# A change to a kernel

A Trainium2 kernel in Tile. Each change is traced through the code before it is run; then its result is given, and at the end why.

## The inputs

The reference program's inputs, by name, type and shape:

~~~text
x: float32 [32, 256, 256]
ctx_1024: float32 [32, 256, 256]
mask_1x1xSxS2_ik0: int32 [1, 1, 256, 256]
L0_attn_Wqa: float32 [256, 64]
L0_attn_Wqb: float32 [64, 256]
L0_attn_Wkva: float32 [256, 32]
L0_attn_Wkvb: float32 [32, 128]
L0_attn_Wout: float32 [256, 256]
L0_attn_bout: float32 [256]
L0_xattn_wq: float32 [256, 256]
L0_xattn_bq: float32 [256]
L0_xattn_wk: float32 [256, 256]
L0_xattn_bk: float32 [256]
L0_xattn_wv: float32 [256, 256]
L0_xattn_bv: float32 [256]
L0_xattn_wo: float32 [256, 256]
L0_xattn_bo: float32 [256]
L0_ffn_w1: float32 [1024, 256]
L0_ffn_b1: float32 [1024]
L0_ffn_w2: float32 [256, 1024]
L0_ffn_b2: float32 [256]
~~~

## The kernel

This version passes the check below.

~~~python
from contextlib import ExitStack
import numpy as np
import concourse.bass as bass
import concourse.tile as tile
from concourse import mybir
from concourse.masks import make_identity
from concourse._compat import with_exitstack
F32 = mybir.dt.float32
F32R = mybir.dt.float32r
BF16 = mybir.dt.bfloat16
F16 = mybir.dt.float16
F8 = mybir.dt.float8e4
I32 = mybir.dt.int32
AF = mybir.ActivationFunctionType
ALU = mybir.AluOpType
AX = mybir.AxisListType
PSUM = bass.MemoryType.PSUM
B, S, E = 32, 256, 256
H, KVH, D = 16, 4, 16
QL, KVL, FF = 64, 32, 1024
P = 128
G = 4
HB = 32
TOK = 2 * S
NI = B * S // TOK
NT = TOK // P
EC = E // P
FC = FF // P
SCALE = D ** -0.5
NEG_CAUSAL = -1.0e30
NEG_MASK = -float(2 ** 32)
LOWEST = -3.0e38
EPS = 1e-5
@with_exitstack
def decoder_layer(
    ctx: ExitStack,
    tc: tile.TileContext,
    x, ctxT, mask,
    w_a, w_q, w_k, w_v, w_out, b_out,
    x_wq, x_bq, x_wk, x_bk, x_wv, x_bv, x_wo, x_bo,
    f_w1, f_b1, f_w2, f_b2,
    cossin, ones2, low, sel,
    out,
):
    nc = tc.nc
    const = ctx.enter_context(tc.tile_pool(name="const", bufs=1))
    act = ctx.enter_context(tc.tile_pool(name="act", bufs=2))
    sm = ctx.enter_context(tc.tile_pool(name="sm", bufs=2))
    p_sc = ctx.enter_context(tc.tile_pool(name="p_sc", bufs=3, space=PSUM))
    p_mm = ctx.enter_context(tc.tile_pool(name="p_mm", bufs=2, space=PSUM))
    def mm_bank(name):
        return p_mm.tile([P, 512], F32, tag="mm", name=name)
    def two_banks(name):
        return p_sc.tile([P, 2, 512], F32, tag="sc", name=name)
    def fetch(t, src):
        nc.sync.dma_start(out=t, in_=src)
        return t
    def load(name, src):
        return fetch(const.tile(list(src.shape), src.dtype, name=name), src)
    def load_x(i):
        xt = act.tile([P, NT, E], F32, tag="x", name=f"x_{i}", bufs=5)
        return fetch(xt, x[i * TOK : (i + 1) * TOK, :].rearrange("(t p) e -> p t e", p=P))
    def load_ctx(i):
        ct = act.tile([P, EC, TOK], F32, tag="ctxT", name=f"ctxT_{i}", bufs=1)
        return fetch(ct, ctxT[:, i * TOK : (i + 1) * TOK].rearrange("(c p) t -> p c t", p=P))
    half = const.tile([P, NT], F32, name="half")
    nc.vector.memset(half, -0.5)
    ident = const.tile([P, P], F32, name="ident")
    make_identity(nc, ident)
    first = load_x(0)
    wa_sb = load("wa_sb", w_a)
    bout_sb = load("bout_sb", b_out)
    wk_f = fetch(sm.tile([P, 2, E], F32, tag="hl", name="wk_f"), w_k)
    wq_f = fetch(sm.tile([P, 2, E], F32, tag="hl", name="wq_f"), w_q)
    cs_sb = load("cs_sb", cossin)
    wv_f = fetch(sm.tile([P, KVH * D], F32, tag="ms", name="wv_f"), w_v)
    low_sb = load("low_sb", low)
    ones2_f = fetch(sm.tile([P, P], F32, tag="ms", name="ones2_f"), ones2)
    sel_f = fetch(act.tile([4 * H, 4, P], F32, tag="oT", name="sel_f"), sel)
    wk_s = const.tile([P, 2, E], F32R, name="wk_s")
    wq_s = [const.tile([P, 2, E], F32R, name=f"wq_{h}") for h in "hl"]
    wv_s = const.tile([P, KVH * D], F32R, name="wv_s")
    ones2_sb = const.tile([P, P], F32R, name="ones2_sb")
    sel_sb = const.tile([4 * H, 4, P], F32R, name="sel_sb")
    causal_qk = const.tile([P, 2, S], BF16, name="causal_qk")
    ident_h = const.tile([P, P], BF16, name="ident_h")
    mb_qk = const.tile([P, 2, S], BF16, name="mb_qk")
    mb_kq = const.tile([P, 2, S], BF16, name="mb_kq")
    keep = const.tile([P, S], F32, name="keep")
    w2_q = const.tile([P, FC, E], F8, name="w2_q")
    b2_q = const.tile([P, E], F16, name="b2_q")
    def latent_weights():
        nc.scalar.copy(wq_s[0], wq_f)
        nc.gpsimd.tensor_tensor(wq_s[1], wq_f, wq_s[0].bitcast(F32), ALU.subtract)
        for w, f in ((wk_s, wk_f), (wv_s, wv_f)):
            hi = sm.tile(list(f.shape), F32R, tag="t", name="hi_w")
            nc.scalar.copy(hi, f)
            nc.vector.scalar_tensor_tensor(w, hi.bitcast(F32), low_sb, f, ALU.mult, ALU.add)
    def score_constants():
        nc.vector.tensor_copy(ones2_sb, ones2_f)
        nc.gpsimd.tensor_copy(sel_sb, sel_f)
        tri_f = sm.tile([P, 2, S], F32, tag="t", name="tri_f")
        nc.gpsimd.memset(tri_f, 0.0)
        for c in range(2):
            nc.gpsimd.affine_select(
                out=tri_f[:, c, :], in_=tri_f[:, c, :], compare_op=ALU.is_ge, fill=NEG_CAUSAL,
                base=c * P, pattern=[[-1, S]], channel_multiplier=1,
            )
        nc.vector.tensor_copy(causal_qk, tri_f)
    def striped(name, shape, n, column):
        tiles = []
        for i in range(n):
            t = const.tile(shape, F32, name=f"{name}_{i}")
            nc.gpsimd.memset(t, 0.0)
            if column is not None:
                nc.gpsimd.memset(t[:, :, :, column : column + 1], 1.0)
            tiles.append(t)
        return tiles
    maxima = striped("maxima", [P, 2, 4, HB], 3, None)
    v_self = striped("v_self", [P, NT, KVH, HB], 1, 1)[0]
    v_cross = striped("v_cross", [P, NT, H, HB], 1, 1)[0]
    mask_t = act.tile([P, 2, 2, S], F32, tag="xn", name="mask_t")
    mask_sb = mask_t[:, 0].bitcast(I32)
    w2_f = [
        act.tile([P, FC // 2, E], F32, tag=tag, name=f"w2_f{h}", bufs=1)
        for h, tag in enumerate(("hq", "xnF"))
    ]
    b2_f = sm.tile([P, E], F32, tag="y16", name="b2_f")
    later = {}
    for name, src in (
        ("xwk", x_wk), ("xbk", x_bk), ("xwv", x_wv), ("xbv", x_bv), ("wout", w_out),
        ("xwq", x_wq), ("xbq", x_bq), ("xwo", x_wo), ("xbo", x_bo), ("w1", f_w1), ("b1", f_b1),
    ):
        later[name] = (const.tile(list(src.shape), src.dtype, name=f"{name}_sb"), src)
    xwk_sb, xbk_sb, xwv_sb, xbv_sb, wout_sb, xwq_sb, xbq_sb, xwo_sb, xbo_sb, w1_sb, b1_sb = (
        t for t, _ in later.values()
    )
    def fetch_later(*names):
        for n in names:
            fetch(*later[n])
    def fetch_mask():
        fetch(mask_sb, mask.rearrange("(c p) k -> p c k", p=P))
    def fetch_w2(h):
        fetch(w2_f[h], f_w2[:, h * FC // 2 : (h + 1) * FC // 2, :])
        if h == 1:
            fetch(b2_f, f_b2)
    def cross_mask():
        nc.vector.tensor_copy(ident_h, ident)
        masked = mask_t[:, 1]
        nc.vector.tensor_scalar(masked, mask_sb, 0.0, None, ALU.is_equal)
        allm = sm.tile([P, 2], F32, tag="ve", name="allm")
        nc.vector.tensor_reduce(allm, masked, AX.X, ALU.min)
        keep_c = sm.tile([P, 2], F32, tag="ve", name="keep_c")
        nc.vector.tensor_scalar(keep_c, allm, -1.0, 1.0, ALU.mult, ALU.add)
        keep_t = act.tile([P, 3, P], F32, tag="oT", name="keep_t")
        nc.vector.memset(keep_t[:, 2], 1.0)
        for c in range(2):
            nc.vector.tensor_scalar(
                masked[:, c, :], masked[:, c, :], keep_c[:, c : c + 1], NEG_MASK,
                ALU.mult, ALU.mult,
            )
            nc.vector.tensor_scalar(
                keep_t[:, c], keep_t[:, 2], keep_c[:, c : c + 1], None, ALU.mult
            )
        nc.vector.tensor_copy(mb_qk, masked)
        return masked, keep_t
    def cross_mask_rows(masked):
        ps = mm_bank("ps_mb")
        for kc in range(2):
            for qc in range(2):
                nc.tensor.transpose(
                    ps[:, kc * S + qc * P : kc * S + (qc + 1) * P],
                    masked[:, qc, kc * P : (kc + 1) * P], ident,
                )
        nc.vector.tensor_copy(mb_kq.rearrange("p c q -> p (c q)"), ps)
    def kept_rows(keep_t):
        ps = mm_bank("ps_keep")
        for c in range(2):
            nc.tensor.matmul(
                ps[:, c * P : (c + 1) * P], keep_t[:, c], ident, start=True, stop=True
            )
        nc.vector.tensor_copy(keep, ps[:, :S])
    def quantized(h):
        nc.vector.tensor_copy(
            w2_q[:, h * FC // 2 : (h + 1) * FC // 2, :], w2_f[h], saturate=False
        )
        if h == 1:
            nc.vector.tensor_copy(b2_q, b2_f)
    class Norm:
        def __init__(self, xin, name):
            self.x, self.name = xin, name
            self.stats = sm.tile([P, NT, 6], F32, tag="stats", name=f"stats_{name}")
            self.mv = sm.tile([P, NT, 2], F32, tag="mv", name=f"mv_{name}")
            self.ve = sm.tile([P, NT], F32, tag="ve", name=f"ve_{name}")
            self.rstd = sm.tile([P, NT], F32, tag="rstd", name=f"rstd_{name}")
            self.xn = act.tile([P, NT, E], F32, tag="xn", name=f"xn_{name}")
        def moments(self, t2):
            two = slice(2 * t2, 2 * t2 + 2)
            for t in range(2 * t2, 2 * t2 + 2):
                nc.vector.bn_stats(self.stats[:, t, :], self.x[:, t, :])
                nc.vector.bn_aggr(self.mv[:, t, :], self.stats[:, t, :])
            nc.gpsimd.tensor_scalar(self.ve[:, two], self.mv[:, two, 1], EPS, None, ALU.add)
            nc.gpsimd.tensor_tensor(self.rstd[:, two], self.ve[:, two], half[:, two], ALU.pow)
        def scaled(self, t2, row):
            two = slice(2 * t2, 2 * t2 + 2)
            for t in range(2 * t2, 2 * t2 + 2):
                nc.vector.tensor_scalar(
                    self.xn[:, t, :], self.x[:, t, :], self.mv[:, t, 0:1],
                    self.rstd[:, t : t + 1], ALU.subtract, ALU.mult,
                )
            if row is not None:
                nc.gpsimd.tensor_tensor(
                    self.x[:, two, :], self.x[:, two, :],
                    row.unsqueeze(1).to_broadcast([P, 2, E]), ALU.add,
                )
    def transposed(xn, xnT, c, name):
        ps = mm_bank(f"ps_T_{name}_{c}")
        for t in range(NT):
            nc.tensor.transpose(ps[:, t * P : (t + 1) * P], xn[:, t, c * P : (c + 1) * P], ident)
        nc.scalar.copy(xnT[:, c, :], ps)
    def spread(job, t, part, e):
        queue = nc.scalar if job.first and e == 1 else nc.sync
        queue.dma_start(out=t, in_=part[e * 64 : (e + 1) * 64])
    def queries(job, c, hl):
        for e in range(2):
            g = 2 * c + e
            t = act.tile([P, TOK], F32R, tag=f"q{g}{job.set}", name=f"q{g}_{job.name}", bufs=1)
            rows = t.bitcast(F32).rearrange("(r s) t -> s r t", s=2)
            for s in range(2):
                spread(job, rows[s], hl[:, s, :].bitcast(F32), e)
            job.q[g] = t
    def keys(job, c, hl):
        for e in range(2):
            g = 2 * c + e
            t = act.tile([P, 2, TOK], F32R, tag=f"k{g}{job.set}", name=f"k{g}_{job.name}", bufs=1)
            rows = t.bitcast(F32).rearrange("(r s) h t -> s r h t", s=2)
            for s in range(2):
                spread(job, rows[s], hl.bitcast(F32), e)
            job.k[g] = [t[:, h, :] for h in range(2)]
    def halves(name):
        return sm.tile([P, 2, TOK], F32R, tag="hl", name=f"hl_{name}")
    def split(name, r):
        hl = halves(name)
        nc.scalar.copy(hl[:, 0, :], r)
        nc.gpsimd.tensor_tensor(hl[:, 1, :], r, hl[:, 0, :].bitcast(F32), ALU.subtract)
        return hl
    def rope(name, parts, a, b, r):
        ps = mm_bank(f"ps_r_{name}")
        for m in range(2):
            for n, w in enumerate(parts):
                nc.tensor.matmul(
                    ps[:, m * S : (m + 1) * S], w[:, m, :], a[:, b * S : (b + 1) * S],
                    start=(n == 0), stop=(n == len(parts) - 1),
                )
        t = sm.tile([P, 2, S], F32, tag="t", name=f"t_{name}")
        nc.vector.tensor_tensor(t, ps.rearrange("p (m s) -> p m s", m=2), cs_sb, ALU.mult)
        nc.gpsimd.tensor_tensor(r[:, b * S : (b + 1) * S], t[:, 0, :], t[:, 1, :], ALU.add)
    def dense_pair(ps, t2, lhs, w, chunks):
        for t in range(2):
            for c in range(chunks):
                o = (2 * t2 + t) * P
                nc.tensor.matmul(
                    ps[:, t * E : (t + 1) * E], lhs[:, c, o : o + P], w[:, c, :],
                    start=(c == 0), stop=(c == chunks - 1),
                )
    class Job:
        def __init__(self, name, n, causal):
            self.name, self.set, self.causal, self.first = name, n % 2, causal, n == 0
            self.q, self.k = {}, {}
            self.num = {}
            self.mx, self.nmT, self.wT = {}, {}, {}
    units = [(g, b) for g in range(G) for b in range(2)]
    turn = [0]
    def row_max(job, u):
        g, b = units[u]
        mx = maxima[turn[0] % len(maxima)]
        turn[0] += 1
        pts = [two_banks(f"s1_{job.name}_{u}_{hp}") for hp in range(2)]
        for c in range(2):
            w = (c + 1) * P if job.causal else S
            for n, k_ in enumerate(job.k[g]):
                for j in range(4):
                    r = j * HB
                    nc.tensor.matmul(
                        pts[j // 2][:, j % 2, c * S : c * S + w],
                        job.q[g][r : r + HB, b * S + c * P : b * S + (c + 1) * P],
                        k_[r : r + HB, b * S : b * S + w],
                        start=(c == 0 and n == 0), stop=(c == 1 and n == 1),
                    )
        m = sm.tile([P, 2, 4], F32, tag="m", name=f"m_{job.name}_{u}")
        for j in range(4):
            for c in range(2):
                w = (c + 1) * P if job.causal else S
                ms = sm.tile([P, S], F32, tag="ms", name=f"ms_{job.name}_{u}_{j}_{c}")
                nc.vector.tensor_tensor_reduce(
                    ms[:, :w], pts[j // 2][:, j % 2, c * S : c * S + w],
                    (causal_qk if job.causal else mb_qk)[:, c, :w],
                    1.0, LOWEST, ALU.add, ALU.max, m[:, c, j : j + 1],
                )
        nc.vector.tensor_scalar(mx.bitcast(F32R)[:, :, :, 0], m, -1.0, None, ALU.mult)
        nc.vector.scalar_tensor_tensor(
            mx[:, :, :, 1], m, -1.0, mx[:, :, :, 0], ALU.mult, ALU.subtract
        )
        job.mx[u] = mx
    def max_rows(job, u):
        mx = job.mx.pop(u)
        ps = mm_bank(f"ps_max_{job.name}_{u}")
        for c in range(2):
            nc.tensor.transpose(
                ps[:, c * P : (c + 1) * P], mx[:, c].rearrange("p j r -> p (j r)"), ident
            )
        nmT = sm.tile([P, S], F32R, tag="nmT", name=f"nmT_{job.name}_{u}")
        nc.scalar.copy(nmT, ps[:, :S])
        job.nmT[u] = nmT
    def weigh(job, u):
        g, b = units[u]
        nmT = job.nmT.pop(u)
        pts = [two_banks(f"s2_{job.name}_{u}_{hp}") for hp in range(2)]
        for c in range(2):
            q0 = c * P if job.causal else 0
            kc = slice(b * S + c * P, b * S + (c + 1) * P)
            for n in range(3):
                for j in range(4):
                    r = j * HB
                    nc.tensor.matmul(
                        pts[j // 2][:, j % 2, c * S : c * S + S - q0],
                        job.k[g][n][r : r + HB, kc] if n < 2 else ones2_sb[r : r + HB, :],
                        job.q[g][r : r + HB, b * S + q0 : (b + 1) * S]
                        if n < 2 else nmT[r : r + HB, q0:S],
                        start=(c == 0 and n == 0), stop=(job.causal and c == 1 and n == 2),
                    )
        n = S + P if job.causal else 2 * S
        job.wT[u] = []
        for hp, pt in enumerate(pts):
            if not job.causal:
                for jj in range(2):
                    nc.tensor.matmul(
                        pt[:, jj, :], ident_h, mb_kq.rearrange("p c x -> p (c x)"),
                        start=False, stop=True,
                    )
            wT = sm.tile([P, 2, 2 * S], F32, tag=f"wT{hp}", name=f"wT_{job.name}_{u}_{hp}")
            nc.scalar.activation(wT[:, :, :n], pt[:, :, :n], AF.Exp, scale=SCALE)
            if job.causal:
                for jj in range(2):
                    o = wT[:, jj, :].rearrange("p (c x) -> p c x", c=4)[:, ::2, :]
                    nc.gpsimd.affine_select(
                        out=o, in_=o, compare_op=ALU.is_ge, fill=0.0, base=0,
                        pattern=[[0, 2], [1, P]], channel_multiplier=-1,
                    )
            job.wT[u].append(wT)
    def values(job, u):
        g, b = units[u]
        av = mm_bank(f"av_{job.name}_{u}")
        wTs = job.wT.pop(u)
        for c in range(2):
            q0 = c * P if job.causal else 0
            for j in range(4):
                head = g if job.causal else 4 * g + j
                nc.tensor.matmul(
                    av[j * HB : (j + 1) * HB, q0:S],
                    job.v[:, 2 * b + c, head, :],
                    wTs[j // 2][:, j % 2, c * S : c * S + S - q0],
                    start=(c == 0), stop=(c == 1),
                )
        if b == 0:
            job.num[g] = sm.tile([P, TOK], F32, tag="num", name=f"num_{job.name}_{g}", bufs=3)
        nc.scalar.copy(job.num[g][:, b * S : (b + 1) * S], av[:, :S])
        if b == 1:
            gather(job, g, job.num.pop(g))
    def gather(job, g, num):
        if g == 0:
            job.oT = act.tile([P, EC, TOK], F32, tag="oT", name=f"oT_{job.name}")
            job.den = sm.tile([2 * H, S], F32, tag="den", name=f"den_{job.name}")
        for b in range(2):
            nc.sync.dma_start(
                out=job.den[b * H + 4 * g : b * H + 4 * g + 4, :],
                in_=num[1::HB, b * S : (b + 1) * S],
            )
        nc.sync.dma_start(
            out=job.oT[g % 2 * 64 : g % 2 * 64 + 64, g // 2, :],
            in_=num.rearrange("(r s) t -> s r t", s=2)[0],
        )
    def invert(job):
        job.rec_f = sm.tile([2 * H, S], F32, tag="rec", name=f"rec_{job.name}", bufs=1)
        nc.vector.reciprocal(job.rec_f, job.den)
        job.rec = sm.tile([4 * H, S], F32R, tag="rechl", name=f"rechl_{job.name}", bufs=1)
        nc.scalar.copy(job.rec[: 2 * H], job.rec_f)
    def lower(job):
        hi = job.rec[: 2 * H].bitcast(F32)
        nc.vector.tensor_tensor(job.rec[2 * H :], job.rec_f, hi, ALU.subtract)
    def divide(job, c):
        ps = mm_bank(f"ps_d_{job.name}_{c}")
        for b in range(2):
            nc.tensor.matmul(
                ps[:, b * S : (b + 1) * S], sel_sb[:, 2 * c + b, :], job.rec,
                start=True, stop=True,
            )
        nc.vector.tensor_tensor(job.oT[:, c, :], ps, job.oT[:, c, :], ALU.mult)
    jobs, steps = [], []
    order = [("a", 0), ("a", 1)]
    for i in range(NI - 2):
        order += [("x", i), ("a", i + 2)]
    order += [("x", NI - 2), ("x", NI - 1)]
    where = {}
    for n, (kind, i) in enumerate(order):
        job = Job(f"{kind}{i}", n, kind == "a")
        where[kind, i] = (8 * n, job)
        steps += [(job, u) for u in range(8)]
    places = {}
    def at(pos, fn):
        places.setdefault(round(2 * pos), []).append(fn)
    def entries(i):
        s0, ja = where["a", i]
        c0, jx = where["x", i]
        st = {}
        tight = i in (0, NI - 1)
        def load():
            st["x"] = first if i == 0 else load_x(i)
        def ln(name, t2, pos, gap):
            def moments():
                if t2 == 0:
                    st["norm"] = Norm(st["x"], f"{name}{i}")
                st["norm"].moments(t2)
            def scaled():
                st["norm"].scaled(t2, {"a": bout_sb, "x": xbo_sb, "f": None}[name])
                if t2 == 1:
                    tag = "xnF" if name == "f" else "xnT"
                    st["xnT"] = act.tile([P, EC, TOK], F32, tag=tag, name=f"xnT_{name}{i}", bufs=1)
            at(pos, moments)
            at(pos + gap, scaled)
        def tr(name, c):
            return lambda: transposed(st["norm"].xn, st["xnT"], c, f"{name}{i}")
        def lat():
            ps = mm_bank(f"ps_lat_{i}")
            for c in range(EC):
                nc.tensor.matmul(
                    ps[: QL + KVL, :], wa_sb[:, c, :], st["xnT"][:, c, :],
                    start=(c == 0), stop=(c == EC - 1),
                )
            hl = halves(f"lat_{i}")
            n = QL + KVL
            nc.scalar.copy(hl[:n, 0, :], ps[:n])
            nc.vector.tensor_tensor(hl[:n, 1, :], ps[:n], hl[:n, 0, :].bitcast(F32), ALU.subtract)
            hl = hl.bitcast(F32)
            st["lq"] = sm.tile([P, TOK], F32R, tag="lq", name=f"lq_{i}", bufs=1)
            st["lk"] = sm.tile([P, TOK], F32R, tag="lk", name=f"lk_{i}", bufs=1)
            for s in range(4):
                nc.sync.dma_start(
                    out=st["lk"].bitcast(F32)[s * KVL : (s + 1) * KVL], in_=hl[QL:n, s % 2, :]
                )
            for s in range(2):
                nc.sync.dma_start(
                    out=st["lq"].bitcast(F32)[s * QL : (s + 1) * QL], in_=hl[:QL, s, :]
                )
        def rotated(kind, c, b):
            def run():
                if b == 0:
                    st["r"] = sm.tile([P, TOK], F32, tag="r", name=f"r{kind}_{i}_{c}")
                parts = [w[:, :, c * P : (c + 1) * P] for w in (wq_s if kind == "q" else [wk_s])]
                rope(f"{kind}{i}_{c}_{b}", parts, st["l" + kind], b, st["r"])
                if b == 1:
                    (keys if kind == "k" else queries)(ja, c, split(f"{kind}{i}_{c}", st["r"]))
            return run
        def value():
            ja.v = v_self
            ps = mm_bank(f"ps_v_{i}")
            for t in range(NT):
                nc.tensor.matmul(
                    ps[:, t * KVH * D : (t + 1) * KVH * D],
                    st["lk"][:, t * P : (t + 1) * P], wv_s, start=True, stop=True,
                )
            nc.scalar.copy(
                ja.v[:, :, :, 0::2],
                ps[:, : NT * KVH * D].rearrange("p (t h d) -> p t h d", t=NT, h=KVH),
            )
        def out_proj(job, w, t2):
            def run():
                ps = mm_bank(f"ps_o_{job.name}_{t2}")
                dense_pair(ps, t2, job.oT, w, EC)
                y = st["x"][:, 2 * t2 : 2 * t2 + 2, :].rearrange("p t e -> p (t e)")
                nc.vector.tensor_tensor(y, ps, y, ALU.add)
            return run
        def ctx_in():
            st["ctx"] = load_ctx(i)
        def xkey(c):
            def run():
                ps = mm_bank(f"ps_xk_{i}_{c}")
                for k in range(EC):
                    nc.tensor.matmul(
                        ps, xwk_sb[:, k, c * P : (c + 1) * P], st["ctx"][:, k, :],
                        start=(k == 0), stop=(k == EC - 1),
                    )
                hl = halves(f"xk{i}_{c}")
                b = xbk_sb[:, c : c + 1]
                nc.scalar.activation(hl[:, 0, :], ps, AF.Identity, bias=b)
                nc.vector.scalar_tensor_tensor(
                    hl[:, 1, :], ps, b, hl[:, 0, :].bitcast(F32), ALU.add, ALU.subtract
                )
                keys(jx, c, hl)
            return run
        def xvalue(t2):
            def run():
                jx.v = v_cross
                ps = mm_bank(f"ps_xv_{i}_{t2}")
                dense_pair(ps, t2, st["ctx"], xwv_sb, EC)
                for t in range(2):
                    nc.vector.tensor_tensor(
                        jx.v[:, 2 * t2 + t, :, 0::2],
                        ps[:, t * E : (t + 1) * E].rearrange("p (h d) -> p h d", h=H),
                        xbv_sb.rearrange("p (h d) -> p h d", h=H), ALU.add,
                    )
            return run
        def xquery(c):
            def run():
                ps = mm_bank(f"ps_xq_{i}_{c}")
                for k in range(EC):
                    nc.tensor.matmul(
                        ps, xwq_sb[:, k, c * P : (c + 1) * P], st["xnT"][:, k, :],
                        start=(k == 0), stop=(k == EC - 1),
                    )
                r = sm.tile([P, TOK], F32, tag="r", name=f"rx_{i}_{c}")
                nc.vector.scalar_tensor_tensor(
                    r.rearrange("p (b s) -> p b s", b=2),
                    ps.rearrange("p (b s) -> p b s", b=2), xbq_sb[:, c : c + 1],
                    keep.unsqueeze(1).to_broadcast([P, 2, S]), ALU.add, ALU.mult,
                )
                queries(jx, c, split(f"xq{i}_{c}", r))
            return run
        def hidden(f):
            def run():
                if f == 0:
                    st["hq"] = act.tile([P, FC, TOK], F8, tag="hq", name=f"hq_{i}", bufs=1)
                ps = mm_bank(f"ps_h_{i}_{f}")
                for c in range(EC):
                    nc.tensor.matmul(
                        ps, w1_sb[:, c, f * P : (f + 1) * P], st["xnT"][:, c, :],
                        start=(c == 0), stop=(c == EC - 1),
                    )
                nc.scalar.activation(
                    st["hq"][:, f, :], ps, AF.Relu, bias=b1_sb[:, f : f + 1], saturate=False
                )
            return run
        def final(t2):
            def run():
                ps = mm_bank(f"ps_y_{i}_{t2}")
                dense_pair(ps, t2, st["hq"], w2_q, FC)
                y16 = sm.tile([P, 2, E], F16, tag="y16", name=f"y16_{i}_{t2}")
                nc.vector.tensor_tensor(
                    y16, ps.rearrange("p (t e) -> p t e", t=2),
                    b2_q.unsqueeze(1).to_broadcast([P, 2, E]), ALU.add,
                )
                y = st["x"][:, 2 * t2 : 2 * t2 + 2, :]
                nc.gpsimd.tensor_tensor(y, y, y16, ALU.add)
                o = i * TOK + 2 * t2 * P
                nc.sync.dma_start(
                    out=out[o : o + 2 * P, :].rearrange("(t p) e -> p t e", p=P), in_=y
                )
            return run
        if i == 0:
            p = dict(load=-16, ln=-11, tr=-9, lat=-8, k0=-7, q0=-6, k1=0, q1=1, v=2)
        elif i == 1:
            p = dict(load=-9, ln=-8, tr=-5.5, lat=-5, k0=-4, q0=-3, k1=-2, q1=-1, v=2.5)
        else:
            p = dict(load=-16, ln=-11, tr=-9, lat=-8, k0=-7, q0=-6, k1=-5, q1=-4, v=-3)
        at(s0 + p["load"], load)
        for c in range(EC):
            ln("a", c, s0 + p["ln"] + c / 2, 1)
            at(s0 + p["tr"] + c / 2, tr("a", c))
            for b in range(2):
                for kind in "kq":
                    at(s0 + p[f"{kind}{c}"] + b / 2, rotated(kind, c, b))
        at(s0 + p["lat"], lat)
        at(s0 + p["v"], value)
        o = s0 + (12.5 if tight else 14)
        at(o - (1 if tight else 2), lambda: invert(ja))
        at(o - (0.5 if tight else 1.5), lambda: lower(ja))
        for t2 in range(2):
            at(o - 0.5 if tight else o - 1 + t2 / 2, lambda c=t2: divide(ja, c))
            at(o + t2 / 2, out_proj(ja, wout_sb, t2))
            ln("x", t2, o + t2 / 2, 0.5 if tight else 1)
        q = o + 2.5 if tight else c0 - 6.5
        for c in range(EC):
            at(o + 2 - tight / 2 + c / 2, tr("x", c))
            at(q + c / 2, xquery(c))
            at(c0 - 5.5 + c / 2, xkey(c))
            at(c0 + 2.5 if i == NI - 1 else c0 - 4.5 + c / 2, xvalue(c))
        at(c0 - 10, ctx_in)
        late = i >= NI - 2
        spots = (17.5, 18.5, 19.5, 20.5, 21.5, 23, 23.5, 25)
        if late:
            spots = [17 + f / 2 for f in range(FC)]
        at(c0 + 12, lambda: invert(jx))
        at(c0 + 12.5, lambda: lower(jx))
        for t2 in range(2):
            at(c0 + 13 + t2 / 2, lambda c=t2: divide(jx, c))
            at(c0 + 14 + t2 / 2, out_proj(jx, xwo_sb, t2))
            ln("f", t2, c0 + 14 + t2 / 2, 1)
            at(c0 + 16 + t2 / 2, tr("f", t2))
            at(c0 + (21 if late else 28.5) + t2 / 2, final(t2))
        for f, p in enumerate(spots):
            at(c0 + p, hidden(f))
    for i in range(NI):
        entries(i)
    at(-8, latent_weights)
    at(-5, score_constants)
    at(-1, fetch_mask)
    at(0.5, lambda: fetch_later("xwk", "xbk", "xwv", "xbv"))
    at(2.5, lambda: fetch_later("wout", "xwq", "xbq", "xwo", "xbo"))
    for h in range(2):
        at(4 + h, lambda h=h: fetch_w2(h))
    at(6, lambda: fetch_later("w1", "b1"))
    found = []
    at(4, lambda: found.extend(cross_mask()))
    at(5, lambda: cross_mask_rows(found[0]))
    at(5.5, lambda: kept_rows(found[1]))
    for h in range(2):
        at(7.5 + h, lambda h=h: quantized(h))
    ctx.enter_context(tc.manual_schedule(engines={mybir.EngineType.PE, mybir.EngineType.SP}))
    n = len(steps)
    for p in range(min(places), max(places) + 1):
        s, b = p // 2, p % 2
        got = lambda lag: steps[s - lag] if s >= 0 and 0 <= s - lag < n else None
        if b == 0:
            if got(0):
                row_max(*got(0))
            if got(1):
                max_rows(*got(1))
        else:
            if got(2):
                weigh(*got(2))
            if got(3):
                values(*got(3))
        for fn in places.get(p, []):
            fn()
def _column(b):
    return np.ascontiguousarray(b.reshape(-1, P).T)
def _chunks(w):
    return np.ascontiguousarray(w.reshape(-1, P, w.shape[1]).transpose(1, 0, 2))
def _swap(w):
    return w.reshape(w.shape[0], -1, 2)[:, :, ::-1].reshape(w.shape)
def _both(w):
    return np.ascontiguousarray(np.stack([w, _swap(w)], axis=1))
def _constants():
    inv = (np.float32(1.0) / np.float32(10000.0) ** (np.arange(0, D, 2, dtype=np.float32) / np.float32(D))).astype(np.float32)
    f = np.outer(np.arange(S, dtype=np.float32), inv).astype(np.float32)
    cs = np.zeros((P // D, D, 2, S), np.float32)
    c, s = np.cos(f).T, np.sin(f).T
    cs[:, 0::2, 0], cs[:, 1::2, 0] = c, c
    cs[:, 0::2, 1], cs[:, 1::2, 1] = -s, s
    sel = np.zeros((2, 2, 2, 8, 2, 2, 8, D), np.float32)
    for b in range(2):
        for c in range(2):
            for h in range(8):
                sel[:, b, c, h, c, b, h] = 1.0
    low = np.zeros((P, 1), np.float32)
    low[2 * KVL :] = -1.0
    ones2 = np.zeros((4, HB, P), np.float32)
    ones2[:, :2] = 1.0
    return {"cossin": cs.reshape(P, 2, S), "ones2": ones2.reshape(P, P), "low": low, "sel": sel.reshape(4 * H, 4, P)}
def _layout(a):
    wkvb = a["L0_attn_Wkvb"].reshape(KVL, KVH, D, 2)
    every = lambda b: np.ascontiguousarray(np.broadcast_to(b, (P, b.shape[0])))
    return {
        "x": a["x"].reshape(B * S, E),
        "ctxT": np.ascontiguousarray(a["ctx_1024"].reshape(B * S, E).T),
        "mask": a["mask_1x1xSxS2_ik0"].reshape(S, S),
        "w_a": _chunks(np.concatenate([a["L0_attn_Wqa"], a["L0_attn_Wkva"]], axis=1)),
        "w_q": np.tile(_both(a["L0_attn_Wqb"]), (2, 1, 1)),
        "w_k": np.tile(_both(np.repeat(wkvb[..., 0], H // KVH, axis=1).reshape(KVL, H * D)), (4, 1, 1)),
        "w_v": np.tile(wkvb[..., 1].reshape(KVL, KVH * D), (4, 1)),
        "w_out": _chunks(a["L0_attn_Wout"]),
        "b_out": every(a["L0_attn_bout"]),
        "x_wq": _chunks(a["L0_xattn_wq"].T),
        "x_bq": _column(a["L0_xattn_bq"]),
        "x_wk": _chunks(a["L0_xattn_wk"].T),
        "x_bk": _column(a["L0_xattn_bk"]),
        "x_wv": _chunks(a["L0_xattn_wv"].T),
        "x_bv": every(a["L0_xattn_bv"]),
        "x_wo": _chunks(a["L0_xattn_wo"].T),
        "x_bo": every(a["L0_xattn_bo"]),
        "f_w1": _chunks(a["L0_ffn_w1"].T),
        "f_b1": np.ascontiguousarray(a["L0_ffn_b1"].reshape(FC, P).T),
        "f_w2": _chunks(a["L0_ffn_w2"].T),
        "f_b2": every(a["L0_ffn_b2"]),
        **_constants(),
    }
def kernel(**inputs):
    import concourse.bacc as _bacc
    from concourse.bass_utils import run_bass_kernel_spmd as _run
    arrays = _layout({k: np.asarray(v) for k, v in inputs.items()})
    nc = _bacc.Bacc("TRN2", target_bir_lowering=False, num_devices=1)
    feeds, args = {}, []
    for name, v in arrays.items():
        v = np.ascontiguousarray(v)
        feeds[f"in_{name}"] = v
        args.append(
            nc.dram_tensor(f"in_{name}", v.shape, mybir.dt.from_np(v.dtype), kind="ExternalInput").ap()
        )
    args.append(nc.dram_tensor("out_y", (B * S, E), F32, kind="ExternalOutput").ap())
    with tile.TileContext(nc) as tc:
        decoder_layer(tc, *args)
    r = _run(nc, [feeds], core_ids=[0])
    return r.results[0]["out_y"].reshape(B, S, E)
~~~

## The check

Each version is built for the chip and then run in the instruction-level simulator with its race detector on. The run must end, and the outputs must be finite and agree with the reference within bounds. A version can fail by a data race, a semaphore race, a deadlock, NaN or inf, wrong values, a read of memory that it has not written, or a refusal by the build. The simulator fills memory that was never written with NaN and refuses most reads of bytes that still belong to an earlier tile. Tile gives a tile its slot at its first write; tiles of one tag take their slots in the order in which the code first writes them, while other ready work may be reordered; a deadlock over slots is found when the kernel is built. The race detector takes semaphore waits and drains, with what follows from them, as order. Queue order serves between TensorE's matmuls and transposes, except in the row-tile case below; on another engine it does not order a compute instruction's write after an earlier compute instruction's read, whatever the distance. It also counts as data races, when nothing orders them, two engines on one PSUM bank and 32-partition quadrant, reads included; two matmuls from different row tiles of one tiling mode into one bank and quadrant; and two Pool instructions in which different Q7 cores both read or both write the same 16 partitions, the cores being counted from each operand's start partition. A wait on an engine's compute instruction covers its earlier compute instructions. Most reads of SBUF or PSUM bytes last written under another tensor's name are refused, padding included.

## Change 1, to the kernel above

~~~diff
--- before.py
+++ after.py
@@ -219,7 +219,7 @@
             nc.tensor.transpose(ps[:, t * P : (t + 1) * P], xn[:, t, c * P : (c + 1) * P], ident)
         nc.scalar.copy(xnT[:, c, :], ps)
     def spread(job, t, part, e):
-        queue = nc.scalar if job.first and e == 1 else nc.sync
+        queue = nc.sync
         queue.dma_start(out=t, in_=part[e * 64 : (e + 1) * 64])
     def queries(job, c, hl):
         for e in range(2):
@@ -615,7 +615,7 @@
     at(5.5, lambda: kept_rows(found[1]))
     for h in range(2):
         at(7.5 + h, lambda h=h: quantized(h))
-    ctx.enter_context(tc.manual_schedule(engines={mybir.EngineType.PE, mybir.EngineType.SP}))
+    ctx.enter_context(tc.manual_schedule(engines={mybir.EngineType.PE, mybir.EngineType.SP, mybir.EngineType.Activation}))
     n = len(steps)
     for p in range(min(places), max(places) + 1):
         s, b = p // 2, p % 2
~~~

### Trace

1. The diff, hunk by hunk.
   - Hunk 1, `spread`: `queue = nc.sync` always. It touches the q/k spreads of job a0 with `e == 1` (tags `q1`, `q3`, `k1`, `k3`, set 0), which used to go out on the ACT queue.
   - Hunk 2, `tc.manual_schedule(engines={PE, SP, Activation})`: every ACT instruction of the main loop (PSUM evacuations, `Exp`, Relu, weight copies) now keeps the order in which the code traces it. No shapes, banks, tags or indices change.

2. Hunk 1. Source and destination are unchanged: `part[e * 64 : (e + 1) * 64]` into `rows[s]`, both SBUF, no cast since both sides are bitcast to F32. The Trainium skill (DMA: Bandwidth & Descriptors) says SP and ACT both issue through HWDGE onto the same 16 engines, so the move is legal. Readers in `row_max` wait on the DMA's completion through the automatic semaphores. Could SP in code order block on a slot? `q{g}0` and `k{g}0` are empty for job a0 (n = 0), so these spreads wait for `split`'s writes of `hl`, not for a slot. Closed, provided those writes can happen.

3. Hunk 2 raises this question: does any ACT instruction in code order wait for something that is released only by a later ACT instruction? Slot waits are the candidates, because a tile takes its slot at its first write. The loop walks `for p in range(min(places), max(places) + 1)` and, within one p, `for fn in places.get(p, [])` in registration order.

4. Registration at the start. `for i in range(NI): entries(i)` runs first, then `at(-8, latent_weights)`. For i = 0, `s0 = 0` and `lat=-8`, so `at(s0 + p["lat"], lat)` also lands on round(2 * -8) = -16. The list at p = -16 therefore holds `lat` of i = 0 before `latent_weights`. i = 1 has s0 = 8, lat at 3; its load is at -1. Neither disturbs this key. The second half of `tr` is at -8.5, p = -17, before both.

5. Tag `hl` in pool `sm`, bufs = 2. First writes in code order: `wk_f` (DMA), `wq_f` (DMA), then `halves("lat_0")`. The first two fill both slots. The third tile's first write is in `lat`: `nc.scalar.copy(hl[:n, 0, :], ps[:n])`, an ACT instruction. It needs `wk_f` or `wq_f` to be released.

6. Who reads those two? Only `latent_weights`:
   - `nc.scalar.copy(wq_s[0], wq_f)` on ACT, then the Pool subtract reading `wq_f` and `wq_s[0]`.
   - `nc.scalar.copy(hi, f)` with f = `wk_f` on ACT, then the Vector `scalar_tensor_tensor`.
   
   Each of the two staging tiles has an ACT reader, and both come after `lat`'s copy in the traced order.

7. Before the change, ACT was outside the manual set. The ready copies of `latent_weights` depend only on loads and could go ahead of `lat`'s blocked copy, so the slots came free. PE order was no obstacle: the next matmuls, `rope` at -7, come after `lat`'s, and `latent_weights` has no PE work. SP's `lk`/`lq` DMAs simply wait behind.

8. After the change, ACT holds `scalar.copy(hl)` at its head. It waits for a release of `wk_f` or `wq_f`; each release depends on an ACT copy queued behind it. Could the other slot save it? No: step 6 puts an ACT reader on both. Could `hl[:n, 1, :]` be written first by Vector? It reads `hl[:n, 0, :]`, so it needs the ACT copy. The cycle is complete: slot wait to later ACT copy to code order to slot wait.

9. Is the manual context active by then? `ctx.enter_context(tc.manual_schedule(...))` stands before the loop, and both functions run inside the loop. The builder's implementation is not printed. Keeping traced order is the plain meaning of the call, and this is the one point on which the finding leans.

10. Three of the remaining staging tags, briefly. `ms` (`wv_f`, `ones2_f`) is drained at -8 and -5, before the first `ms_` tile at step 0. `oT` has `sel_f` read at -5, `keep_t` at 4 to 5.5, and job a0's tile only afterwards from `gather`. `t`: the two `hi_w` tiles are consumed inside `latent_weights`, before `rope` at -7. These close in code order, and none of them undoes step 8.

11. Weighing. Hunk 1 is sound. Hunk 2 leaves ACT with a circular slot wait at its second group of work, p = -16, on every schedule that honours the order. Slot deadlocks are found at build time, so nothing later (values, races) would be reached. The forecast is a deadlock over tag `hl`.

Verdict before the run: it deadlocks (chance of passing: 5 in 100).

### Result

The version deadlocked.

~~~text
DeadlockException: Deadlock detected!
Tile hl_lat_0_178 (needed by I-179, InstTensorCopy from kernel.py::442) is waiting for a slot of tag 'hl' of pool 'sm' (bufs=2); all of that tag's slots are held by wk_f_83, wq_f_85.
If the tiles on a line above must be live at the same time, raise bufs= for their tag or give some of them another tag.
  line 700, in kernel: with tile.TileContext(nc) as tc:
~~~

## Trying a fix

Steps 5 to 8 found it: `hl_lat_0_178`, first written by I-179, waits on `wk_f_83` and `wq_f_85`. `latent_weights` must come before `lat`. The same slip awaits at 15: the a2 `xnT` copy precedes x0's `xquery(1)`, so later `tr` follows it.

~~~diff
--- before.py
+++ after.py
@@ -562,5 +562,5 @@
             p = dict(load=-9, ln=-8, tr=-5.5, lat=-5, k0=-4, q0=-3, k1=-2, q1=-1, v=2.5)
         else:
-            p = dict(load=-16, ln=-11, tr=-9, lat=-8, k0=-7, q0=-6, k1=-5, q1=-4, v=-3)
+            p = dict(load=-16, ln=-11, tr=-8.5, lat=-8, k0=-7, q0=-6, k1=-5, q1=-4, v=-3)
         at(s0 + p["load"], load)
         for c in range(EC):
@@ -602,5 +602,5 @@
     for i in range(NI):
         entries(i)
-    at(-8, latent_weights)
+    at(-8.5, latent_weights)
     at(-5, score_constants)
     at(-1, fetch_mask)
~~~

Both staging tiles are read before `lat`. The a2 transposes move to 15.5 and 16, after x0's last query by registration and before `lat` at 16, so ACT no longer holds both `mm` banks. Tag `xn` keeps its two-slot spacing, and no tile is added. The remaining risk is another backward slot wait or a race exposed by the new order; the counted tags show none. Chance of passing: 85 in 100.

The patched version passed the check.

The run confirms that Activation can stay in the ordered set once both lines move; the patch cures the fault for the check, and was not run on a chip. The `tr=-8.5` hunk was not tested alone, so the wait at 15 is read from the code, not shown. That line also moves the transposes of every i from 3 on, where no such overlap with `xquery` occurs, and gives up half a position of lead there.

## Why change 1 failed

An engine that keeps traced order cannot reach a read that frees a slot while an earlier traced instruction of its own waits for that slot. Here the order within p = -16 is the order of registration: `entries(i)` runs before `at(-8, latent_weights)`. That the listed engines keep code order is inferred from the call's name and the results.

The first kernel has the same registration order and the same two slots. Leaving ACT free to reorder protected it.

On a chip. The build stops while the instructions are being ordered, so no program exists and nothing reaches a chip.

The trace in hindsight. The forecast of the trace was right; steps 4 to 8 decide it.

Step 10 is false in "job a0's tile only afterwards from `gather`". `values` for u = 1 runs at s = 4, p = 9, and calls `gather` with g = 0 there. `keep_t` is written at p = 8 and read by `kept_rows` at 5.5, p = 11, so a0's `oT` tile comes in between. Two slots still suffice, because `sel_f` is read at -5.

Step 10 also lists only the `hi_w` tiles for `t` and omits `tri_f` at -5. It looks at staging tags alone, so it does not reach `xnT`, whose single slot is asked for by the ACT copy in a2's `transposed` at 15 while x0's `xquery(1)` reads the old tile at 15.5. By then both `mm` slots hold tiles that wait for ACT, `ps_T_a2_0` and the `av` tile of p = 31, and the `av` copy stands behind the blocked one. Step 9 rested on a guess about the unprinted builder; the results support it.

To carry over. When an engine is added to the set that keeps code order, check for each shared tag whether a tile's first write on that engine precedes, in traced order, uses of the tiles holding all its slots that are made by that engine or depend on its later work, including the order of registration within one position.
